# A change to a kernel

A Trainium2 kernel in raw Bass. Each change is traced through the code before it is run; then its result is given, and at the end why.

## The inputs

From the reference program:

~~~python
kernel_name = 'mk_decoder_postln_d2_seqx_r4_166b43'
~~~

The reference program's inputs, by name, type and shape:

~~~text
x: float32 [4, 512, 256]
ctx_768: float32 [4, 1024, 192]
L0_attn_w_attn: float32 [768, 256]
L0_attn_b_attn: float32 [768]
L0_attn_w_proj: float32 [256, 256]
L0_attn_b_proj: float32 [256]
L0_xattn_Wq: float32 [256, 256]
L0_xattn_bq: float32 [256]
L0_xattn_Wk: float32 [256, 192]
L0_xattn_bk: float32 [256]
L0_xattn_Wv: float32 [256, 192]
L0_xattn_bv: float32 [256]
L0_xattn_Wo: float32 [256, 256]
L0_xattn_bo: float32 [256]
L0_ffn_norm_gamma: float32 [256]
L0_ffn_slot_norm_gamma: float32 [256]
L0_ffn_slot_embeds: float32 [8, 128, 256]
L0_ffn_w1: float32 [8, 256, 1024]
L0_ffn_b1: float32 [8, 1024]
L0_ffn_w2: float32 [8, 1024, 256]
L0_ffn_b2: float32 [8, 256]
L1_attn_w_qkv: float32 [256, 768]
L1_attn_w_o: float32 [256, 256]
L1_xattn_wq: float32 [256, 256]
L1_xattn_bq: float32 [256]
L1_xattn_wk: float32 [192, 256]
L1_xattn_bk: float32 [256]
L1_xattn_wv: float32 [192, 256]
L1_xattn_bv: float32 [256]
L1_xattn_wo: float32 [256, 256]
L1_xattn_bo: float32 [256]
L1_ffn_ln1_g: float32 [256]
L1_ffn_ln1_b: float32 [256]
L1_ffn_ln2_g: float32 [256]
L1_ffn_ln2_b: float32 [256]
L1_ffn_Wq: float32 [256, 256]
L1_ffn_bq: float32 [256]
L1_ffn_Wk: float32 [256, 256]
L1_ffn_bk: float32 [256]
L1_ffn_Wv: float32 [256, 256]
L1_ffn_bv: float32 [256]
L1_ffn_Wp: float32 [256, 256]
L1_ffn_bp: float32 [256]
L1_ffn_gate_W: float32 [256, 8]
L1_ffn_gate_b: float32 [8]
L1_ffn_exp_W1: float32 [8, 256, 1024]
L1_ffn_exp_b1: float32 [8, 1024]
L1_ffn_exp_W2: float32 [8, 1024, 256]
L1_ffn_exp_b2: float32 [8, 256]
~~~

## The kernel

This version passes the check below. Parts that the changes do not touch are left out, as marked.

~~~python
from contextlib import ExitStack, contextmanager
import concourse.bass as bass
from concourse import mybir
import numpy as np
F32 = mybir.dt.float32
F32R = mybir.dt.float32r
BF16 = mybir.dt.bfloat16
U32 = mybir.dt.uint32
ALU = mybir.AluOpType
ACT = mybir.ActivationFunctionType
AX_X = mybir.AxisListType.X
P = 128
BATCH, SEQ, D = 4, 512, 256
T = BATCH * SEQ
NT = T // P
QT = SEQ // P
DK = D // P
CTX_SEQ, CTX_D = 1024, 192
CP = CTX_D // 2
CT = BATCH * CTX_SEQ
HEADS, HD = 16, 16
GH = 4
GROUPS = HEADS // GH
GD = GH * HD
NG = BATCH * GROUPS
EXPERTS, SLOTS, HID = 8, 128, 1024
HM = HID // P
TILES = 2 * T // P + EXPERTS - 1
# ... lines 29 to 31 left out
SHIFT_ROW = 96
SHIFT_END = SHIFT_ROW + 3
STACK = P
def wait_for(eng, sem, count):
    if isinstance(count, int) and count <= 0:
        return
    eng.wait_ge(sem, count)
class Core:
    def __init__(self, nc, ctx, args, out):
# ... lines 41 to 43 left out
        self.psum = ctx.enter_context(nc.psum_tensor("psum", [P, 8, BANK], F32))
    def sem(self, name):
        sem = self.stage_ctx.enter_context(self.nc.semaphore(name))
        self.stage_sems.append(sem)
        return sem
# ... lines 49 to 70 left out
    c.x_tok = c.keep("x_tok", [P, NT, D])
    c.xT = c.keep("xT", [P, DK, T])
    c.rows = c.keep("rows", [P, NT, D])
    c.ident = c.keep("ident", [P, P])
    c.ident_bf = c.keep("ident_bf", [P, P], BF16)
    c.mask_qk = c.keep("mask_qk", [P, P], BF16)
    c.mask_kq = c.keep("mask_kq", [P, P], BF16)
    c.eps = c.keep("eps", [P, 1])
# ... lines 79 to 109 left out
def stage_norm(c, name, src, tiles, layernorm=False, affine=None, rms=None, keep_tok=None, dstT=None, out=None):
    nc = c.nc
    with ExitStack() as ctx:
# ... lines 113 to 115 left out
        mean_var = sb("mean_var", [P, 2, tiles, 2])
        root = sb("root", [P, 2, tiles])
        rstd = sb("rstd", [P, 2, tiles])
        squares = sb("squares", [P, 2, D])
        gain = sb("gain", [P, D])
        bias = sb("bias", [P, D])
        if keep_tok is None and (affine or rms):
            keep_tok = sb("rows", [P, tiles, D])
        coef_in, dve, rooted = c.sem(f"{name}_coef_in"), c.sem(f"{name}_dve"), c.sem(f"{name}_rooted")
        rows_ready, turned, evacuated = c.sem(f"{name}_rows_ready"), c.sem(f"{name}_turned"), c.sem(f"{name}_evacuated")
        stored = c.sem(f"{name}_stored")
        passes = int(layernorm) + int(affine is not None)
        rows = keep_tok if (affine or rms) else src
        coefs = list(affine or ()) + ([rms] if rms else [])
        with nc.Block() as block:
# ... lines 131 to 204 left out
            def _(act):
                squared = 0
# ... lines 207 to 211 left out
                if rms:
                    if layernorm:
                        act.wait_ge(dve, 3 * tiles + 1)
                    for t in range(tiles):
                        if t >= 2:
                            act.wait_ge(evacuated, t - 1)
                        act.activation(squares[:, t % 2, :], src[:, t, :], ACT.Square,
                                       accum_out=root[:, n, t:t + 1]).then_inc(evacuated, 1)
# ... lines 220 to 223 left out
                    squared = tiles + 1
                if dstT is not None:
                    for u in range(tiles // QT * DK):
                        act.wait_ge(turned, u + 1)
                        act.activation(dstT[:, u % DK, u // DK * SEQ:u // DK * SEQ + SEQ], c.psum[:, u % 8, :],
                                       ACT.Copy).then_inc(evacuated, 1)
                    act.wait_ge(evacuated, squared + tiles // QT * DK)
EARLY = 2
# ... lines 232 to 237 left out
        at = slice(HD * blk, HD * (blk + 1))
# ... lines 239 to 242 left out
def shift_parts(v, s_shift, at, max_parts, row_max, rest, shift):
# ... lines 244 to 246 left out
    v.tensor_scalar(shift[:, :, 0], row_max[:, :], -1.0, None, ALU.mult).then_inc(s_shift, 1)
# ... lines 248 to 251 left out
    v.tensor_copy(shift[:, :, 1], rest[:, 0, :]).then_inc(s_shift, 1)
    v.wait_ge(s_shift, at + 4)
    v.tensor_tensor(rest[:, 1, :], rest[:, 0, :], shift[:, :, 1], ALU.subtract).then_inc(s_shift, 1)
    v.wait_ge(s_shift, at + 5)
    v.tensor_copy(shift[:, :, 2], rest[:, 1, :]).then_inc(s_shift, 1)
@staged
def stage_between(c, name, front=None, layernorm=False, affine=None, rms=None, copy_to=None, rows_to=None,
                  project=None, context=None, early=None, out=None, prefetch=()):
    nc, a = c.nc, c.args
    with ExitStack() as ctx:
        def sb(n, shape, dt=F32):
            return ctx.enter_context(nc.sbuf_tensor(f"{name}_{n}", shape, dt))
        def sem(n):
            return c.sem(f"{name}_{n}")
        CHUNKS = NT // QT
        rows = rows_to if (affine or rms) else c.x_tok
# ... lines 268 to 273 stand in the diff
            wo, bo, oT = sb("wo", [P, DK, D]), sb("bo", [P, D]), sb("oT", [P, 2, DK, P])
        if front and front[0] == "gather":
            _, share, place, results_dram = front
            gathered = sb("gathered", [P, NT, 2, D])
            got = [sem(f"got{t}") for t in range(NT)]
        if normed:
            stats, mean_var = sb("stats", [P, NT, 6]), sb("mean_var", [P, 2, NT, 2])
            root, rstd = sb("root", [P, 2, NT]), sb("rstd", [P, 2, NT])
        coefs = list(affine or ()) + ([rms] if rms else [])
        coef = [sb(f"coef{i}", [P, D]) for i in range(len(coefs))]
        squares = sb("squares", [P, 2, D]) if rms else None
        jobs, w_loads, no_bias = [], [], []
        jobs_before = [0] * (CHUNKS + 1)
        def add_jobs(n, what, src, rows_of, tiles, chunk, per):
            split, values = what
# ... lines 289 to 293 left out
                    jobs.append(("value", src, rows_of, tiles[-1][0], None, values[1], h, chunk * BANK, per))
        def weight_tiles(n, what, rows_of):
            split, values = what
# ... lines 297 to 308 left out
        if project:
            own_tiles = weight_tiles("own", project, P)
# ... lines 311 to 316 left out
            for n in range(CHUNKS):
# ... lines 318 to 322 left out
                jobs_before[n + 1] = len(jobs)
        if project:
            held = sb("held", [P, HELD, 2, BANK])
        JOB_BANKS = 3 if early else 4
        UNIT_BANKS = (2, 3, 7)
        unit_after = []
        if early:
# ... lines 330 to 336 stand in the diff
            max_parts = [sb(f"early_max{i}", [P, U]) for i in range(EARLY)]
            row_max, rest = sb("early_row_max", [P, GH * QT]), sb("early_rest", [P, 2, GH * QT])
        s_qk = [sem(f"early_in{i}") for i in range(EARLY)]
        unit_full, unit_read, s_shift = sem("early_full"), sem("early_read"), sem("early_shift")
        front_in, coef_in, w_in, ctx_in = sem("front_in"), sem("coef_in"), sem("w_in"), sem("ctx_in")
        zeroed, biased, copied = sem("zeroed"), sem("biased"), sem("copied")
        o_turned, o_read, projected, added = sem("o_turned"), sem("o_read"), sem("projected"), sem("added")
        measured, aggregated, rooted, inverted = sem("measured"), sem("aggregated"), sem("rooted"), sem("inverted")
        plain_done, rows_ready, squared, scaled = sem("plain_done"), sem("rows_ready"), sem("squared"), sem("scaled")
        turned, xT_ready = sem("turned"), sem("xT_ready")
        bank_full, head_done, bank_read = sem("bank_full"), sem("head_done"), sem("bank_read")
        stored, base = c.slot_stored, list(c.slot_count)
        halves, out_stored = sem("halves"), sem("out_stored")
        with nc.Block() as block:
            @block.sync
            def _(sp):
# ... lines 353 to 379 left out
                if out is not None:
# ... lines 381 to 384 left out
                    sp.wait_ge(out_stored, 16 * CHUNKS)
# ... lines 386 to 388 left out
            front_loads = 16 * (1 + (b_out is not None)) if front and front[0] == "output" else 0
            @block.gpsimd
            def _(pool):
                for tile in no_bias:
                    pool.memset(tile[:, :], 0.0).then_inc(zeroed, 1)
                if front and front[0] == "gather":
                    for t in range(NT):
                        for x in range(2):
                            pool.indirect_dma_start(gathered[:, t, x, :], None, results_dram[:, :],
                                                    bass.IndirectOffsetOnAxis(ap=place[:, x, t:t + 1], axis=0)
                                                    ).then_inc(got[t], 16)
                if front_loads == 32:
                    pool.wait_ge(front_in, front_loads)
                    for t in range(NT):
                        pool.tensor_tensor(c.x_tok[:, t, :], c.x_tok[:, t, :], bo[:, :], ALU.add).then_inc(biased, 1)
                if copy_to is not None:
                    for t in range(NT):
                        pool.wait_ge(plain_done, t // QT * QT + QT)
                        pool.tensor_copy(copy_to[:, t, :], c.x_tok[:, t, :]).then_inc(copied, 1)
            @block.tensor
            def _(pe):
                def output_of(n):
                    def turn(t):
                        wait_for(pe, o_read, t - 1)
                        for k in range(DK):
# ... lines 414 to 421 stand in the diff
                            turn(t + 1)
                        pe.wait_ge(o_read, t + 1)
                        wait_for(pe, added, t - 1)
                        for k in range(DK):
                            ins = pe.matmul(c.psum[:, FRONT_BANK + t % 2, 0:D], oT[:, t % 2, k, :], wo[:, k, :],
                                            start=k == 0, stop=k == DK - 1)
                        ins.then_inc(projected, 1)
                def combine_of(n):
                    for t in range(n * QT, n * QT + QT):
                        wait_for(pe, added, t - 1)
# ... lines 432 to 434 left out
                        ins.then_inc(projected, 1)
                def turn_rows(n):
                    if normed:
                        pe.wait_ge(rows_ready, QT * (n + 1))
                    for k in range(DK):
                        wait_for(pe, xT_ready, (n - 1) * DK + k + 1)
# ... lines 441 to 443 left out
                        ins.then_inc(turned, 1)
                def maximum_scores(w):
                    i, (j, qt, k0, width) = w // U, units[w % U]
                    if w % U == 0:
                        pe.wait_ge(s_qk[i], 128)
                    if w == 0 and front:
                        pe.wait_ge(added, NT)
                    wait_for(pe, unit_read, w - 2)
                    bank = UNIT_BANKS[w % 3]
# ... lines 453 to 458 left out
                def products(first, end):
                    for u in range(first, end):
# ... lines 461 to 464 left out
                        bank = JOB_BANK + u % JOB_BANKS
                        for half in range(1 if kind == "split" else 2):
                            for k in range(2):
                                if kind == "split":
                                    ins = pe.matmul(c.psum[:, bank, :], w[:, k, part * P:(part + 1) * P],
                                                    src[:, k, token:token + BANK], start=k == 0, stop=k == 1)
                                else:
                                    t = token + (2 * part + half) * P
                                    ins = pe.matmul(c.psum[:, bank, half * D:(half + 1) * D], src[:, k, t:t + P],
                                                    w[:, k, :], start=k == 0, stop=k == 1)
                        ins.then_inc(bank_full, 1)
                        for x in range(len(unit_after)):
                            if unit_after[x] == u:
# ... lines 478 to 485 stand in the diff
                            if n == 1:
                                pe.wait_ge(w_in, 16 * w_own)
                            pe.wait_ge(xT_ready, DK * n)
                            products(jobs_before[n - 1], jobs_before[n])
            @block.scalar
            def _(act):
                def heads(first, end):
                    for u in range(first, end):
                        kind, _, _, _, b, _, part, _, _ = jobs[u]
                        if kind == "split":
                            act.wait_ge(bank_full, u + 1)
                            if u >= HELD:
# ... lines 498 to 531 stand in the diff
                            wait_for(act, zeroed, len(no_bias))
                        else:
                            heads(jobs_before[n - 1], jobs_before[n])
            @block.vector
            def _(v):
# ... lines 537 to 543 left out
                def norms(n):
                    own = slice(n * QT, n * QT + QT)
                    tiles = range(n * QT, n * QT + QT)
                    for i, kind in enumerate(passes):
                        seq = n * len(passes) + i
                        if front and i == 0:
                            v.wait_ge(added, QT * (n + 1))
                        for t in tiles:
                            v.bn_stats(stats[:, t, :], c.x_tok[:, t, :]).then_inc(measured, 1)
                        v.wait_ge(measured, QT * (seq + 1))
                        for t in tiles:
                            v.bn_aggr(mean_var[:, i, t, :], stats[:, t, :]).then_inc(aggregated, 1)
                        v.wait_ge(aggregated, QT * (seq + 1))
                        v.wait_ge(rooted, n * (len(passes) + bool(rms)) + i + 1)
                        small(v.reciprocal(rstd[:, i, own], root[:, i, own]))
                        if kind == "plain":
                            for t in tiles:
                                v.tensor_scalar(c.x_tok[:, t, :], c.x_tok[:, t, :], mean_var[:, i, t, 0:1],
                                                rstd[:, i, t:t + 1], ALU.subtract, ALU.mult
                                                ).then_inc(plain_done if affine or rms else rows_ready, 1)
                            if affine or rms:
                                v.wait_ge(plain_done, QT * (n + 1))
                        else:
                            if n == 0:
                                v.wait_ge(coef_in, 32)
                            for t in tiles:
                                v.scalar_tensor_tensor(rows[:, t, :], c.x_tok[:, t, :], mean_var[:, i, t, 0:1],
                                                       coef[0][:, :], ALU.subtract, ALU.mult).then_inc(scaled, 1)
                            v.wait_ge(scaled, QT * (n + 1))
                            for t in tiles:
                                v.scalar_tensor_tensor(rows[:, t, :], rows[:, t, :], rstd[:, i, t:t + 1],
                                                       coef[1][:, :], ALU.mult, ALU.add).then_inc(rows_ready, 1)
                    if rms:
                        v.wait_ge(rooted, (n + 1) * (len(passes) + 1))
                        small(v.tensor_scalar(root[:, 1, own], root[:, 1, own], 1e-12, None, ALU.max))
                        small(v.reciprocal(rstd[:, 1, own], root[:, 1, own]))
                        small(v.tensor_scalar(rstd[:, 1, own], rstd[:, 1, own], float(D) ** 0.5, None, ALU.mult))
                        if n == 0:
                            v.wait_ge(coef_in, 16)
                        for t in tiles:
                            v.scalar_tensor_tensor(rows[:, t, :], c.x_tok[:, t, :], rstd[:, 1, t:t + 1], coef[0][:, :],
                                                   ALU.mult, ALU.mult).then_inc(rows_ready, 1)
# ... lines 586 to 594 left out
                def tails(first, end):
                    nonlocal heads
                    for u in range(first, end):
                        kind, _, _, _, b, _, part, _, _ = jobs[u]
                        bank = c.psum[:, JOB_BANK + u % JOB_BANKS, :]
                        if kind == "split":
                            heads += 1
                            v.wait_ge(head_done, heads)
                            v.scalar_tensor_tensor(held[:, u % HELD, 1, :].bitcast(F32R), bank, b[:, part:part + 1],
                                                   held[:, u % HELD, 0, :], ALU.add, ALU.subtract).then_inc(bank_read, 1)
                        else:
                            v.wait_ge(bank_full, u + 1)
                            if u >= HELD:
                                v.wait_ge(stored[u % HELD], base[u % HELD] + 16 * (u // HELD))
                            v.tensor_copy(held[:, u % HELD, 0, :].rearrange("p (g t d) -> p t g d", g=GROUPS, t=2),
                                          bank.rearrange("p (t g d) -> p t g d", t=2, g=GROUPS)).then_inc(bank_read, 1)
# ... lines 611 to 637 stand in the diff
                            wait_for(v, zeroed, len(no_bias))
                        else:
                            tails(jobs_before[n - 1], jobs_before[n])
def attention_plan(KT, units, causal):
    def queries(t):
        return SEQ - t * P if causal else SEQ
    slots = [(t, h) for t in range(KT) for h in range(2)]
    load = [2 * queries(t) + (queries(t) if h else 0) for t, h in slots]
    cost = [unit[3] + P for unit in units]
    plan, u = [], 0
    for s, (t, h) in enumerate(slots):
# ... lines 649 to 656 stand in the diff
        if s == 4:
            plan.append(("turn", -1, 0))
    return plan + [("unit", 2, v) for v in range(u, len(units))]
@staged
def stage_attention(c, name, q_dram, k_dram, v_dram, v_bias, o_tok, keys, causal):
    nc = c.nc
    KT = keys // P
    units = max_units(keys, causal)
    U = len(units)
# ... lines 666 to 675 stand in the diff
            same = [x for i, x in enumerate(ring_uses) if i % 3 == at % 3 and (body < n or i < at)]
            same = [x for x in same if exists(body, x)]
            if same:
                what, ahead, index = same[-1]
                return what, ahead + body - n, index
        return None
    with ExitStack() as ctx:
        def sb(n, shape, dt=F32):
            return ctx.enter_context(nc.sbuf_tensor(f"{name}_{n}", shape, dt))
        qs = [sb(f"q{i}", [STACK, GH, SEQ], F32R) for i in range(NB)]
        ks = [sb(f"k{i}", [STACK, GH, keys], F32R) for i in range(NB)]
        v_raw = [sb(f"v_raw{i}", [P, KT, GD]) for i in range(2)]
        v_aug = [sb(f"v_aug{i}", [P, KT, GH, 32]) for i in range(2)]
        bias = sb("v_bias", [P, D])
        probs = [sb(f"p{i}", [P, GH, SEQ]) for i in range(2)]
        max_parts = sb("max_parts", [P, U])
        row_max = sb("row_max", [P, GH * QT])
        rest = sb("rest", [P, 2, GH * QT])
        shift = sb("shift", [P, GH * QT, 3], BF16)
# ... lines 695 to 709 stand in the diff
            return t * P if causal else 0
        def ring_bank(event):
            return RING[ring_uses.index(event) % 3]
        with nc.Block() as block:
            def for_groups(eng, body):
# ... lines 715 to 721 left out
            def run_plan(eng, handlers):
                def body(n, b, r, like):
                    for event in plan:
                        what, ahead, index = event
                        if what in handlers and exists(like, event):
                            g = (r + ahead) % GROUPS
                            batch = b + (r + ahead - g) // GROUPS
                            handlers[what](n + ahead, batch, g, index, n, like, event)
                body(-1, -1, 3, -1)
                for_groups(eng, body)
                body(NG, BATCH, 0, NG)
# ... lines 733 to 739 stand in the diff
                                 ).then_inc(s_vin[r % 2], 16)
                if v_bias is not None:
                    sp.dma_start(bias[:, :], v_bias.partition_broadcast(P)).then_inc(s_bias, 16)
                for_groups(sp, body)
            @block.gpsimd
            def _(pool):
                steps = 0
# ... lines 747 to 760 stand in the diff
                    own = bias[:, r * GD:(r + 1) * GD].rearrange("p (j d) -> p j d", d=HD).unsqueeze(1)
# ... lines 762 to 767 stand in the diff
                def wait_bank(n, like, event):
                    found = bank_before(like, event)
                    if found is None:
                        return
# ... lines 772 to 785 stand in the diff
                    bank = ring_bank(event)
                    ins = pe.matmul(c.psum[:, bank, 0:width], qs[r][0:SHIFT_ROW, j, qt * P:(qt + 1) * P],
                                    ks[r][0:SHIFT_ROW, j, k0:k0 + width], start=True, stop=not causal)
                    if causal:
# ... lines 790 to 825 stand in the diff
                    q0 = first_query(t)
                    for j in range(GH):
                        ins = pe.matmul(c.psum[32 * j:32 * j + 32, PV_BANK, q0:SEQ], v_aug[r % 2][:, t, j, :],
                                        probs[t % 2][:, j, q0:SEQ], start=t == 0, stop=t == KT - 1)
                    ins.then_inc(s_pv, 1)
                def turn(g, b, r, _, n, like, event):
                    pe.wait_ge(s_osum, g + 1)
                    wait_bank(n, like, event)
                    for qt in range(QT):
# ... lines 835 to 862 stand in the diff
                    v.wait_ge(s_unit_full, (g - EARLY) * U + u + 1)
                    if u == 0:
                        wait_for(v, s_shift, SHIFT_STEPS * (g - EARLY))
                    v.reduce_max(max_parts[:, u:u + 1], c.psum[:, ring_bank(event), 0:units[u][3]],
# ... lines 867 to 873 stand in the diff
                    turned = c.psum[:, ring_bank(event), :].rearrange("p (a c) -> p a c", c=32)
                    wait_for(v, s_norm, 2 * g)
                    v.reciprocal(recip[:, :].unsqueeze(2), turned[:, :, HD:HD + 1]).then_inc(s_norm, 1)
                    v.wait_ge(s_norm, 2 * g + 1)
                    dst = o_tok[:, bass.ds(b * QT, QT), r * GD:(r + 1) * GD].rearrange("p q (j d) -> p q j d", d=HD)
# ... lines 879 to 885 stand in the diff
def stage_experts(c, name, w1, b1, w2, b2, tokens_of, eo):
    nc = c.nc
    with ExitStack() as ctx:
        def sb(n, shape, dt=F32):
            return ctx.enter_context(nc.sbuf_tensor(f"{name}_{n}", shape, dt))
        up = [sb(f"up{i}", [P, DK, HID]) for i in range(2)]
# ... lines 892 to 899 left out
        tiles = BANK // P
        UP_BANKS = 4
        with nc.Block() as block:
# ... lines 903 to 940 left out
            def _(act):
                def body(e, pair, r):
                    act.wait_ge(w_in[r], (pair + 1) * per_load)
                    wait_for(act, s_down, e * tiles)
                    for m in range(HM):
                        act.wait_ge(s_up, e * HM + m + 1)
                        act.activation(hidden[:, m, :], c.psum[:, m % UP_BANKS, :], ACT.Gelu,
                                       bias=up_bias[r][:, m:m + 1]).then_inc(s_gelu, 1)
# ... lines 949 to 977 left out
def stage_soft_routes(c, h_tok, slot_T, slots_T, combine):
    nc = c.nc
    with ExitStack() as ctx:
        def sb(n, shape, dt=F32):
            return ctx.enter_context(nc.sbuf_tensor(f"route_{n}", shape, dt))
        def sem(n):
            return c.sem(f"route_{n}")
# ... lines 985 to 990 left out
        DEEP, TURN_BANK = 3, 6
# ... lines 992 to 994 left out
        s_full, s_low, s_exp, s_inverse = sem("full"), sem("low"), sem("exp"), sem("inverse")
# ... lines 996 to 1000 left out
        with nc.Block() as block:
            @block.tensor
            def _(pe):
                def fill(i):
                    kind, b, n = jobs[i]
                    if i >= DEEP:
                        if i - DEEP in place:
                            pe.wait_ge(s_exp, place[i - DEEP] + 1)
                        else:
                            pe.wait_ge(s_slots, slots_before(i - DEEP) + 1)
                    if kind == "slots":
                        pe.wait_ge(s_out, max(place[x] for x in soft if jobs[x][:2] == ("dispatch", b)) + 1)
                    for h in range(banks(i)):
                        bank = c.psum[:, 2 * (i % DEEP) + h, :]
                        if kind == "dispatch":
                            for k in range(DK):
                                ins = pe.matmul(bank, slot_T[:, k, n * SLOTS:(n + 1) * SLOTS],
                                                c.xT[:, k, b * SEQ:(b + 1) * SEQ], start=k == 0, stop=k == DK - 1)
                        elif kind == "combine":
                            t = b * SEQ + n * P
                            for k in range(DK):
                                ins = pe.matmul(bank, c.xT[:, k, t:t + P], slot_T[:, k, h * BANK:(h + 1) * BANK],
                                                start=k == 0, stop=k == DK - 1)
                        else:
                            for q in range(QT):
                                ins = pe.matmul(bank, h_tok[:, b * QT + q, n * P:(n + 1) * P],
                                                dispatch[:, q, h * BANK:(h + 1) * BANK], start=q == 0, stop=q == QT - 1)
                    ins.then_inc(s_full, 1)
                def turn(i):
# ... lines 1030 to 1045 left out
            def _(v):
# ... lines 1047 to 1052 left out
                def scale(i):
# ... lines 1054 to 1057 left out
                    own = probs[:, n % DEEP, 0:banks(i), :]
# ... lines 1059 to 1065 left out
            def _(act):
                def exps(i):
# ... lines 1068 to 1106 left out
        share = keep("share", [P, NT, 2])
# ... lines 1108 to 1127 left out
def stage_routed_experts(c, up, up_in, down, down_in, expert_of, rows_dram, results_dram):
# ... lines 1129 to 1131 left out
    X_BANK, UP_BANK, TURN_BANK, DOWN_BANK = 0, 1, 3, 5
    with ExitStack() as ctx:
        def sb(n, shape, dt=F32):
            return ctx.enter_context(nc.sbuf_tensor(f"routed_{n}", shape, dt))
        def sem(n):
            return c.sem(f"routed_{n}")
        bias = sb("bias", [P, EXPERTS * HM])
# ... lines 1139 to 1148 left out
        FIRST, PAIRS = 5, (TILES - 1 - 5) // 2
# ... lines 1150 to 1272 left out
def stage_gate(c, gate_w, gate_b, down_b, gate_in, share, place, expert_of, block_in, h_tok, rows_dram,
               rows_filled, prefetch):
    nc, a = c.nc, c.args
    E = EXPERTS
# ... lines 1277 to 1279 left out
        def sem(n):
            return c.sem(f"gate_{n}")
        weight_T = c.xT[0:E, 0, :]
        logits, top = sb("logits", [P, NT, E]), sb("top", [P, NT, 8])
        at, at_f = sb("at", [P, NT, 8], U32), sb("at_f", [P, NT, 8])
# ... lines 1285 to 1288 left out
        both = sb("both", [P, NT, E], BF16)
        earlier = sb("earlier", [P, NT + 1, E], BF16)
        over = sb("over", [P, E, NT])
        count, tiles_of, last, first = sb("count", [P, E]), sb("tiles_of", [P, E]), sb("last", [P, E]), sb("first", [P, E])
# ... lines 1293 to 1296 left out
        s_full, s_dve, s_exp = sem("full"), sem("dve"), sem("exp")
# ... lines 1298 to 1419 left out
def build(nc, args, out, upto=99):
    with ExitStack() as ctx:
# ... lines 1422 to 1437 left out
        w, bias = a["L0_attn_w_attn"], a["L0_attn_b_attn"]
# ... lines 1439 to 1453 left out
        rows_filled = ctx.enter_context(nc.semaphore("rows_filled"))
        x_rows = a["x"].rearrange("b s d -> (b s) d")
        fills = [(rows_dram[at:min(at + T, TILES * P), :], x_rows[0:min(T, TILES * P - at), :], rows_filled)
                 for at in range(0, TILES * P, T)]
# ... lines 1458 to 1463 left out
        token_moe(c, dict(front=("output", c.rows, wp, bp)), block_in, dict(layernorm=True, out=out),
                  rows_dram, rows_filled)
# ... lines 1466 to 1471 left out
    for name, value in inputs.items():
# ... lines 1473 to 1486 left out
~~~

## The check

Each version is built for the chip and then run in the instruction-level simulator with its race detector on. The run must end, and the outputs must be finite and agree with the reference within bounds. A version can fail by a data race, a semaphore race, a deadlock, NaN or inf, wrong values, a read of memory that it has not written, or a refusal by the build. The simulator fills memory that was never written with NaN and refuses most reads of bytes that still belong to an earlier tile. The race detector takes semaphore waits and drains, with what follows from them, as order. Queue order serves between TensorE's matmuls and transposes, except in the row-tile case below; on another engine it does not order a compute instruction's write after an earlier compute instruction's read, whatever the distance. It also counts as data races, when nothing orders them, two engines on one PSUM bank and 32-partition quadrant, reads included; two matmuls from different row tiles of one tiling mode into one bank and quadrant; and two Pool instructions in which different Q7 cores both read or both write the same 16 partitions, the cores being counted from each operand's start partition. A wait on an engine's compute instruction covers its earlier compute instructions. Most reads of SBUF or PSUM bytes last written under another tensor's name are refused, padding included.

## Change 1, to the kernel above

~~~diff
--- before.py
+++ after.py
@@ -268,6 +268,7 @@
         passes = (["plain"] if layernorm else []) + (["affine"] if affine else [])
         normed = bool(passes or rms)
         TURN_BANK, FRONT_BANK, JOB_BANK = 0, 2, 4
+        fronts = [[0], [1, 2]] + [[n + 1] for n in range(2, CHUNKS - 1)] + [[], []]
         HELD = 4 if front and front[0] == "combine" else 8
         if front and front[0] == "output":
             _, o_tok, w_out, b_out = front
@@ -330,7 +331,7 @@
             q_dram, k_dram, keys, causal = early
             units = max_units(keys, causal)
             U = len(units)
-            first_job = jobs_before[CHUNKS - 2]
+            first_job = jobs_before[1] + 5
             unit_after = [first_job + w * (len(jobs) - first_job) // (EARLY * U) for w in range(EARLY * U)]
             qs = [sb(f"early_q{i}", [4 * HD, GH, SEQ], F32R) for i in range(EARLY)]
             ks = [sb(f"early_k{i}", [4 * HD, GH, keys], F32R) for i in range(EARLY)]
@@ -414,8 +415,7 @@
                             ins = pe.transpose(c.psum[:, TURN_BANK + t % 2, k * P:(k + 1) * P],
                                                o_tok[:, t, k * P:(k + 1) * P], c.ident[:, :])
                         ins.then_inc(o_turned, 1)
-                    if n >= 2:
-                        pe.wait_ge(xT_ready, (n - 1) * DK)
+                    wait_for(pe, xT_ready, (n - 2) * DK)
                     turn(n * QT)
                     for t in range(n * QT, n * QT + QT):
                         if t + 1 < n * QT + QT:
@@ -478,8 +478,9 @@
                                 maximum_scores(x)
                 wait_for(pe, front_in, front_loads)
                 for n in range(CHUNKS + 1):
-                    if n < CHUNKS and front and front[0] != "gather":
-                        (output_of if front[0] == "output" else combine_of)(n)
+                    for m in fronts[n]:
+                        if front and front[0] != "gather":
+                            (output_of if front[0] == "output" else combine_of)(m)
                     if n and out is None:
                         turn_rows(n - 1)
                         if project:
@@ -498,34 +499,44 @@
                                 act.wait_ge(stored[u % HELD], base[u % HELD] + 16 * (u // HELD))
                             act.activation(held[:, u % HELD, 0, :].bitcast(F32R), c.psum[:, JOB_BANK + u % JOB_BANKS, :],
                                            ACT.Identity, bias=b[:, part:part + 1]).then_inc(head_done, 1)
+                def output_turned(n):
+                    for t in range(n * QT, n * QT + QT):
+                        act.wait_ge(o_turned, t + 1)
+                        wait_for(act, projected, t - 1)
+                        act.activation(oT[:, t % 2, :, :],
+                                       c.psum[:, TURN_BANK + t % 2, 0:DK * P].rearrange("p (k n) -> p k n", k=DK),
+                                       ACT.Copy).then_inc(o_read, 1)
+                def rows_turned(n):
+                    for k in range(DK):
+                        act.wait_ge(turned, DK * n + k + 1)
+                        act.activation(c.xT[:, k, n * SEQ:(n + 1) * SEQ], c.psum[:, TURN_BANK + k, :],
+                                       ACT.Copy).then_inc(xT_ready, 1)
+                def roots(n):
+                    own = slice(n * QT, n * QT + QT)
+                    for i in range(len(passes)):
+                        act.wait_ge(aggregated, QT * (n * len(passes) + i + 1))
+                        act.activation(root[:, i, own], mean_var[:, i, own, 1], ACT.Sqrt,
+                                       bias=c.eps[:, :]).then_inc(rooted, 1)
+                    if rms:
+                        if layernorm:
+                            act.wait_ge(plain_done, QT * (n + 1))
+                        for t in range(n * QT, n * QT + QT):
+                            wait_for(act, squared, t - 1)
+                            act.activation(squares[:, t % 2, :], c.x_tok[:, t, :], ACT.Square,
+                                           accum_out=rstd[:, 1, t:t + 1]).then_inc(squared, 1)
+                        act.wait_ge(squared, QT * (n + 1))
+                        act.activation(root[:, 1, own], rstd[:, 1, own], ACT.Sqrt).then_inc(rooted, 1)
                 for n in range(CHUNKS + 1):
-                    if n < CHUNKS and front and front[0] == "output":
-                        for t in range(n * QT, n * QT + QT):
-                            act.wait_ge(o_turned, t + 1)
-                            wait_for(act, projected, t - 1)
-                            act.activation(oT[:, t % 2, :, :],
-                                           c.psum[:, TURN_BANK + t % 2, 0:DK * P].rearrange("p (k n) -> p k n", k=DK),
-                                           ACT.Copy).then_inc(o_read, 1)
+                    for m in fronts[n][:-1]:
+                        if front and front[0] == "output":
+                            output_turned(m)
+                        roots(m)
+                    if fronts[n] and front and front[0] == "output":
+                        output_turned(fronts[n][-1])
                     if n and out is None:
-                        for k in range(DK):
-                            act.wait_ge(turned, DK * (n - 1) + k + 1)
-                            act.activation(c.xT[:, k, (n - 1) * SEQ:n * SEQ], c.psum[:, TURN_BANK + k, :],
-                                           ACT.Copy).then_inc(xT_ready, 1)
-                    if n < CHUNKS:
-                        own = slice(n * QT, n * QT + QT)
-                        for i in range(len(passes)):
-                            act.wait_ge(aggregated, QT * (n * len(passes) + i + 1))
-                            act.activation(root[:, i, own], mean_var[:, i, own, 1], ACT.Sqrt,
-                                           bias=c.eps[:, :]).then_inc(rooted, 1)
-                        if rms:
-                            if layernorm:
-                                act.wait_ge(plain_done, QT * (n + 1))
-                            for t in range(n * QT, n * QT + QT):
-                                wait_for(act, squared, t - 1)
-                                act.activation(squares[:, t % 2, :], c.x_tok[:, t, :], ACT.Square,
-                                               accum_out=rstd[:, 1, t:t + 1]).then_inc(squared, 1)
-                            act.wait_ge(squared, QT * (n + 1))
-                            act.activation(root[:, 1, own], rstd[:, 1, own], ACT.Sqrt).then_inc(rooted, 1)
+                        rows_turned(n - 1)
+                    if fronts[n]:
+                        roots(fronts[n][-1])
                     if project:
                         if n == 0:
                             act.wait_ge(w_in, 16 * w_own)
@@ -611,27 +622,31 @@
                         for x in range(len(unit_after)):
                             if unit_after[x] == u:
                                 maximum(x)
+                def add_front(n):
+                    tiles = range(n * QT, n * QT + QT)
+                    if front[0] == "gather":
+                        for x in range(2):
+                            for t in tiles:
+                                if x == 0:
+                                    v.wait_ge(got[t], 32)
+                                else:
+                                    v.wait_ge(halves, t + 1)
+                                v.scalar_tensor_tensor(c.x_tok[:, t, :], gathered[:, t, x, :], share[:, t, x:x + 1],
+                                                       c.x_tok[:, t, :], ALU.mult, ALU.add
+                                                       ).then_inc(added if x else halves, 1)
+                        return
+                    for t in tiles:
+                        v.wait_ge(projected, t + 1)
+                        if front_loads == 32:
+                            v.wait_ge(biased, t + 1)
+                        v.tensor_tensor(c.x_tok[:, t, :], c.psum[:, FRONT_BANK + t % 2, 0:D], c.x_tok[:, t, :],
+                                        ALU.add).then_inc(added, 1)
                 for n in range(CHUNKS + 1):
-                    if n < CHUNKS:
-                        if front and front[0] == "gather":
-                            for x in range(2):
-                                for t in range(n * QT, n * QT + QT):
-                                    if x == 0:
-                                        v.wait_ge(got[t], 32)
-                                    else:
-                                        v.wait_ge(halves, t + 1)
-                                    v.scalar_tensor_tensor(c.x_tok[:, t, :], gathered[:, t, x, :], share[:, t, x:x + 1],
-                                                           c.x_tok[:, t, :], ALU.mult, ALU.add
-                                                           ).then_inc(added if x else halves, 1)
-                        elif front:
-                            for t in range(n * QT, n * QT + QT):
-                                v.wait_ge(projected, t + 1)
-                                if front_loads == 32:
-                                    v.wait_ge(biased, t + 1)
-                                v.tensor_tensor(c.x_tok[:, t, :], c.psum[:, FRONT_BANK + t % 2, 0:D], c.x_tok[:, t, :],
-                                                ALU.add).then_inc(added, 1)
+                    for m in fronts[n]:
+                        if front:
+                            add_front(m)
                         if normed:
-                            norms(n)
+                            norms(m)
                     if project:
                         if n == 0:
                             v.wait_ge(w_in, 16 * w_own)
@@ -649,8 +664,8 @@
         while u < len(units) and sum(cost[:u]) * sum(load) <= sum(load[:s]) * sum(cost):
             plan.append(("unit", 2, u))
             u += 1
-        if KT - 1 <= s < KT - 1 + GH:
-            plan.append(("shift", 1, s - KT + 1))
+        if s in (3, 5):
+            plan.append(("shift", 1, (s - 3) // 2))
         plan.append(("scores", 0, s))
         if h == 1:
             plan += [("values", 0, t - 1)] if t else [("values", -1, KT - 1), ("drain", -1, 0)]
@@ -666,10 +681,16 @@
     scale = 1.0 / float(HD) ** 0.5
     NB = 4
     PV_BANK, RING = 6, (4, 5, 7)
+    PAIRS = 2 * KT + 2
     plan = attention_plan(KT, units, causal)
-    ring_uses = [x for x in plan if x[0] in ("unit", "shift", "turn")]
+    ring_uses = [x for x in plan if x[0] in ("unit", "turn")]
     def exists(n, event):
         return (EARLY if event[0] == "unit" else 0) <= n + event[1] < NG
+    def pair_use(n, like, event):
+        own = [x for x in plan if x[0] in ("scores", "shift") and exists(like, x)].index(event)
+        return own if like < 0 else 2 + PAIRS * n + own
+    def pair_banks(like, event):
+        return 2 * (pair_use(like, like, event) % 2)
     def bank_before(n, event):
         at = ring_uses.index(event)
         for body in (n, n - 1, n - 2):
@@ -695,15 +716,14 @@
         o_sum = sb("o_sum", [P, SEQ])
         recip = sb("recip", [P, QT * GH])
         s_set, s_key_set = c.sem(f"{name}_set"), c.sem(f"{name}_key_set")
-        FILLS = (1, 3, 6, 8)
+        FILLS = (1, 4, 3, 6)
         s_bias = c.sem(f"{name}_v_bias")
         s_qk = [c.sem(f"{name}_qk_in{i}") for i in range(NB)]
         s_vin = [c.sem(f"{name}_v_in{i}") for i in range(2)]
         s_vaug = c.sem(f"{name}_v_aug")
         s_unit_full, s_unit_read = c.sem(f"{name}_unit_full"), c.sem(f"{name}_unit_read")
         s_shift = c.sem(f"{name}_shift")
-        s_row_full, s_row = c.sem(f"{name}_row_full"), c.sem(f"{name}_row")
-        s_score, s_exp = c.sem(f"{name}_score"), c.sem(f"{name}_exp")
+        s_pair_full, s_pair_read = c.sem(f"{name}_pair_full"), c.sem(f"{name}_pair_read")
         s_pv = c.sem(f"{name}_pv")
         s_osum, s_turn, s_norm = c.sem(f"{name}_o_sum"), c.sem(f"{name}_turn"), c.sem(f"{name}_norm")
         def first_query(t):
@@ -733,7 +753,8 @@
             @block.sync
             def _(sp):
                 def body(n, b, r, like):
-                    wait_for(sp, s_score, 2 * KT * (n - NB + 1))
+                    if not isinstance(n, int) or n >= NB:
+                        sp.wait_ge(s_pair_full, 2 + PAIRS * (n - NB + 1))
                     load_stacks(sp, qs[r], ks[r], n, q_dram, k_dram, s_qk[r])
                     wait_for(sp, s_vaug, n - 1)
                     sp.dma_start(v_raw[r % 2][:, :, :], v_dram[bass.ds(n, 1), :, :, :].rearrange("o p t d -> p (o t) d")
@@ -747,14 +768,16 @@
                 if v_bias is None:
                     pool.memset(bias[:, :], 0.0).then_inc(s_bias, 1)
                 pool.wait_ge(s_bias, 1 if v_bias is None else 16)
-                for i in range(NB):
-                    fills = [(qs[i][64:STACK, :, :].bitcast(F32), 0.0)]
-                    fills += [(v_aug[i][:, :, :, :], 1.0)] if i < 2 else []
-                    fills += [(ks[i][64:STACK, :, :].bitcast(F32), 1.0)] if i >= EARLY else []
-                    for ap, value in fills:
-                        pool.memset(ap, value).then_inc(s_set, 1)
-                        steps += 1
-                        pool.wait_ge(s_set, steps)
+                def fill(ap, value):
+                    nonlocal steps
+                    pool.memset(ap, value).then_inc(s_set, 1)
+                    steps += 1
+                    pool.wait_ge(s_set, steps)
+                def fill_queries(i):
+                    fill(qs[i][64:STACK, :, :].bitcast(F32), 0.0)
+                fill_queries(0)
+                fill(v_aug[0][:, :, :, :], 1.0)
+                fill_queries(2)
                 def body(n, b, r, like):
                     pool.wait_ge(s_vin[r % 2], 16 * (b * (GROUPS // 2) + r // 2 + 1))
                     wait_for(pool, s_pv, KT * (n - 1))
@@ -762,6 +785,11 @@
                     pool.tensor_tensor(v_aug[r % 2][:, :, :, 0:HD],
                                        v_raw[r % 2][:, :, :].rearrange("p t (j d) -> p t j d", d=HD),
                                        own.to_broadcast([P, KT, GH, HD]), ALU.add).then_inc(s_vaug, 1)
+                    if like == 0:
+                        pool.wait_ge(s_vaug, 1)
+                        fill_queries(1)
+                        fill(v_aug[1][:, :, :, :], 1.0)
+                        fill_queries(3)
                 for_groups(pool, body)
             @block.tensor
             def _(pe):
@@ -772,14 +800,13 @@
                     what, ahead, index = found
                     if what == "unit":
                         pe.wait_ge(s_unit_read, (n + ahead - EARLY) * U + index + 1)
-                    elif what == "turn":
+                    else:
                         pe.wait_ge(s_norm, 2 * (n + ahead + 1))
-                    else:
-                        pe.wait_ge(s_row, GH * (n + ahead) + index + 1)
                 def unit(g, b, r, u, n, like, event):
                     if u == 0:
                         if like + 2 < NB:
                             pe.wait_ge(s_set, FILLS[like + 2])
+                            pe.wait_ge(s_key_set, like + 3)
                         pe.wait_ge(s_qk[r], 128 * (b + 1))
                     wait_bank(n, like, event)
                     j, qt, k0, width = units[u]
@@ -790,36 +817,37 @@
                         ins = pe.matmul(c.psum[:, bank, qt * P:(qt + 1) * P], c.ident_bf[:, :],
                                         c.mask_qk[:, :], start=False, stop=True)
                     ins.then_inc(s_unit_full, 1)
-                def shift_row(g, b, r, j, n, like, event):
+                def shift_rows(g, b, r, h, n, like, event):
                     early = like + 1 < EARLY
                     source = c.early_shift[like + 1] if early else shift
-                    if j == 0 and not early:
+                    if h == 0 and not early:
                         pe.wait_ge(s_shift, SHIFT_STEPS * (g - EARLY + 1))
-                    wait_bank(n, like, event)
-                    for qt in range(QT):
-                        ins = pe.matmul(c.psum[SHIFT_ROW:SHIFT_END, ring_bank(event), qt * P:(qt + 1) * P],
-                                        source[:, j * QT + qt, :], c.ident_bf[:, :], start=True, stop=True)
-                    ins.then_inc(s_row_full, 1)
+                    use = pair_use(n, like, event)
+                    wait_for(pe, s_pair_read, use - 1)
+                    for j in range(2 * h, 2 * h + 2):
+                        bank = pair_banks(like, event) + j % 2
+                        for qt in range(QT):
+                            ins = pe.matmul(c.psum[SHIFT_ROW:SHIFT_END, bank, qt * P:(qt + 1) * P],
+                                            source[:, j * QT + qt, :], c.ident_bf[:, :], start=True, stop=True)
+                    ins.then_inc(s_pair_full, 1)
                 def scores(g, b, r, s, n, like, event):
                     t, h = s // 2, s % 2
-                    if t == 0:
-                        if like < EARLY and h == 0:
-                            pe.wait_ge(s_set, FILLS[like])
-                            pe.wait_ge(s_key_set, like + 1)
-                            pe.wait_ge(s_qk[r], 128 * (b + 1))
-                        pe.wait_ge(s_row, GH * g + 2 * h + 2)
-                    wait_for(pe, s_exp, 2 * KT * g + s - 1)
+                    if s == 0 and like < EARLY:
+                        pe.wait_ge(s_set, FILLS[like])
+                        pe.wait_ge(s_key_set, like + 1)
+                        pe.wait_ge(s_qk[r], 128 * (b + 1))
+                    pe.wait_ge(s_pair_read, pair_use(n, like, event) - 1)
                     q0 = first_query(t)
                     for j in range(2 * h, 2 * h + 2):
-                        bank = 2 * (s % 2) + j % 2
+                        bank = pair_banks(like, event) + j % 2
                         ins = pe.matmul(c.psum[:, bank, q0:SEQ], ks[r][0:STACK, j, t * P:(t + 1) * P],
                                         qs[r][0:STACK, j, q0:SEQ], start=True, stop=not causal)
                         if causal:
                             ins = pe.matmul(c.psum[:, bank, q0:q0 + P], c.ident_bf[:, :], c.mask_kq[:, :],
                                             start=False, stop=True)
-                    ins.then_inc(s_score, 1)
+                    ins.then_inc(s_pair_full, 1)
                 def values(g, b, r, t, n, like, event):
-                    pe.wait_ge(s_exp, 2 * KT * g + 2 * t + 2)
+                    pe.wait_ge(s_pair_read, pair_use(g, like + event[1], ("scores", 0, 2 * t + 1)) + 1)
                     if t == 0:
                         pe.wait_ge(s_vaug, g + 1)
                         wait_for(pe, s_osum, g)
@@ -835,28 +863,30 @@
                         ins = pe.transpose(c.psum[:, ring_bank(event), qt * P:(qt + 1) * P],
                                            o_sum[:, qt * P:(qt + 1) * P], c.ident[:, :])
                     ins.then_inc(s_turn, 1)
-                run_plan(pe, {"unit": unit, "shift": shift_row, "scores": scores, "values": values, "turn": turn})
+                run_plan(pe, {"unit": unit, "shift": shift_rows, "scores": scores, "values": values, "turn": turn})
             @block.scalar
             def _(act):
-                def shift_row(g, b, r, j, n, like, event):
-                    if j == 0 and like + 1 < EARLY:
+                def shift_rows(g, b, r, h, n, like, event):
+                    if h == 0 and like + 1 < EARLY:
                         act.wait_ge(s_set, FILLS[like + 1])
-                    act.wait_ge(s_row_full, GH * g + j + 1)
-                    act.activation(qs[r][SHIFT_ROW:SHIFT_END, j, :], c.psum[SHIFT_ROW:SHIFT_END, ring_bank(event), :],
-                                   ACT.Copy).then_inc(s_row, 1)
+                    act.wait_ge(s_pair_full, pair_use(n, like, event) + 1)
+                    first = pair_banks(like, event)
+                    act.activation(qs[r][SHIFT_ROW:SHIFT_END, 2 * h:2 * h + 2, :],
+                                   c.psum[SHIFT_ROW:SHIFT_END, first:first + 2, :], ACT.Copy).then_inc(s_pair_read, 1)
                 def exps(g, b, r, s, n, like, event):
                     t, h = s // 2, s % 2
                     q0 = first_query(t)
-                    act.wait_ge(s_score, 2 * KT * g + s + 1)
+                    first = pair_banks(like, event)
+                    act.wait_ge(s_pair_full, pair_use(n, like, event) + 1)
                     wait_for(act, s_pv, KT * g + t - 1)
                     act.activation(probs[t % 2][:, 2 * h:2 * h + 2, q0:SEQ],
-                                   c.psum[:, 2 * (s % 2):2 * (s % 2) + 2, q0:SEQ], ACT.Exp,
-                                   scale=scale).then_inc(s_exp, 1)
+                                   c.psum[:, first:first + 2, q0:SEQ], ACT.Exp,
+                                   scale=scale).then_inc(s_pair_read, 1)
                 def drain_outputs(g, b, r, _, n, like, event):
                     act.wait_ge(s_pv, KT * (g + 1))
                     wait_for(act, s_turn, g)
                     act.activation(o_sum[:, :], c.psum[:, PV_BANK, :], ACT.Copy).then_inc(s_osum, 1)
-                run_plan(act, {"shift": shift_row, "scores": exps, "drain": drain_outputs})
+                run_plan(act, {"shift": shift_rows, "scores": exps, "drain": drain_outputs})
             @block.vector
             def _(v):
                 def unit(g, b, r, u, n, like, event):
@@ -867,7 +897,7 @@
                                  axis=AX_X).then_inc(s_unit_read, 1)
                     if u == U - 1:
                         v.wait_ge(s_unit_read, U * (g - EARLY + 1))
-                        wait_for(v, s_row_full, GH * g)
+                        v.wait_ge(s_pair_full, pair_use(n, like, ("shift", 1, 1)) + 1)
                         shift_parts(v, s_shift, SHIFT_STEPS * (g - EARLY), max_parts, row_max, rest, shift)
                 def normalise(g, b, r, _, n, like, event):
                     v.wait_ge(s_turn, g + 1)
@@ -879,7 +909,7 @@
                     v.tensor_tensor(dst, turned[:, :, 0:HD].rearrange("p (q j) d -> p q j d", j=GH),
                                     recip[:, :].rearrange("p (q j) -> p q j", j=GH).unsqueeze(3)
                                     .to_broadcast([P, QT, GH, HD]), ALU.mult).then_inc(s_norm, 1)
-                for i in range(EARLY):
+                for i in range(NB):
                     v.memset(ks[i][64:STACK, :, :].bitcast(F32), 1.0).then_inc(s_key_set, 1)
                 run_plan(v, {"unit": unit, "turn": normalise})
 @staged
~~~

### Trace

1. Hunks in order.
   - `fronts`: new chunk schedule.
   - `first_job`: moved to `jobs_before[1] + 5`.
   - `output_of`: its `xT_ready` wait becomes `(n - 2) * DK` (banks 0, 1).
   - PE, ACT and DVE chunk loops of `stage_between`: regrouped around `fronts`.
   - Attention plan: two "shift" events at s = 3 and 5, moved from ring banks 4, 5, 7 to the pair banks 0–3.
   - `FILLS`, Pool fills and key memsets: reordered.
   - `s_row_full`, `s_row`, `s_score` and `s_exp`: merged into `s_pair_full` and `s_pair_read`.
   - SP reload wait and DVE shift wait: recounted.

2. `fronts` with CHUNKS = 16/4 = 4: `[[0],[1,2],[3],[],[]]`, length 5, which matches `range(CHUNKS + 1)`. PE runs fronts 0, 1, 2, rows 0, front 3, rows 1, rows 2, rows 3.
   - ACT at n = 1 runs turned(1), roots(1), turned(2), rows_turned(0), roots(2).
   - DVE at n = 1 runs add(1), norms(1), add(2), norms(2), tails.
   - Can these block each other? PE in front 2 needs `o_read` from turned(2). ACT reaches it after roots(1), which needs `aggregated` from norms(1), which needs only front 1. rows_turned(0) needs PE's rows 0, after front 2 and `rows_ready` 4. No cycle.
   - Counts of `rooted`, `aggregated` and `squared` still rise in chunk order 0, 1, 2, 3.

3. Banks 0 and 1 alternate between output transposes and row turns.
   - Fronts 1 and 2 precede any row turn, so their waits of -2 and 0 are rightly skipped. Front 3 waits `xT_ready` 2, which is rows 0 evacuated.
   - Rows 0 after front 2: each tile passed `pe.wait_ge(o_read, t + 1)`, so ACT has finished reading both banks. The same holds for rows 1 after front 3. Rows 2 waits counts 3 and 4.
   - With `out` set and an output front, the wait would never be met; the removed wait had the same need of `xT_ready`, and the printed final call with `out` reaches `token_moe`, whose interior is left out.

4. Early units now begin in chunk 1's jobs, at n = 2. They use banks 2, 3 and 7.
   - Does a front still use 2 or 3? Front 3 is issued before those products, and unit 0 has `pe.wait_ge(added, NT)`. DVE runs add(3) before tails of chunk 1, so 16 is reachable. Jobs have banks 4–6 when `early` is set.
   - Unit w waits `unit_read` w - 2, the reader of w - 3, right for three banks. DVE performs `maximum(x)` behind the tail of the same job, so it does not wait for a later job.
   - The data are groups 0 and 1, both of batch 0, whose queries come from chunk 0. PE waits `s_qk[i]` 128. The SP lines that issue those loads are left out; if they came behind a later job's store this would hang, but nothing printed shows that.

5. Pair numbering. KT = 4 gives PAIRS = 10; KT = 8 gives 18. The prologue has shift uses 0 and 1 (scores of body -1 do not exist). Body n starts at 2 + PAIRS·n with order s0, s1, s2, shift0, s3, s4, shift1, s5 and so on.
   - PAIRS is even, so bank parity depends on the place in the body alone.
   - The last body has no shifts; it numbers 0 to 2KT - 1, contiguous. `exists(like, ...)` supplies this, and `values` from the epilogue asks with like - 1, the last body's numbering.

6. Bank reuse: PE before use u waits `s_pair_read` u - 1, meaning use u - 2 was read. First score, use 2, waits 1; use 3 waits 2. ACT handles shifts and scores in the same plan order, so the count names the right reader.
   - The removed `s_row` wait: does a score see its shift row? Group 0, s0 waits 1 (heads 0, 1 copied); s1 waits 2 (heads 2, 3). Group g > 0: s0 waits 1 + PAIRS·g. Shift1 of g completes at count 2 + PAIRS·(g-1) + 7, which is below it because PAIRS ≥ 10. The dropped wait is covered.
   - `values` waits pair_use(scores 2t+1) + 1, hence both halves' exps.

7. The shift copy: ACT reads `c.psum[96:99, first:first+2, :]`, 3×2×512, into `qs[r][96:99, 2h:2h+2, :]`, the same shape. Each matmul fills 128 columns of one bank with `start=True`; four fill the bank. The Trainium skill's PSUM page says a start clears bits, not data, over the written quadrant, so earlier quarters keep their values. The older score readers of these qs rows precede the later PE increment that ACT awaits.

8. Fill counts: qs0 = 1, v_aug0 = 2, qs2 = 3, then in body 0 qs1 = 4, v_aug1 = 5, qs3 = 6. `FILLS = (1, 4, 3, 6)` matches by index.
   - Pool's body 0 depends on v loads only, so ACT's wait for 4 at shift0 of body 0 is met. v_aug1 is filled and waited before Pool's body 1 adds into it.
   - Are ones in `ks[2]` and `ks[3]` set before reads? DVE writes all four; units wait `s_key_set` 3 and 4. Scores of those groups follow on PE. For qs2, ACT's later shift write is ordered through PE unit, `s_unit_full`, `s_shift`, PE shift, `s_pair_full`.

9. SP reload of group n waits 2 + PAIRS·(n - 3), exactly through the last score of group n - 4. Constant n < 4 is skipped. DVE's overwrite of `shift` waits the second shift of the same body, which read the older values; the next group's shift waits `s_shift`.
   - Could that DVE wait block PE before shift1? The last causal unit needs about 91% of cost, while load before s = 5 is 4992/6400 = 78%; it comes later. For uniform 1024 keys it is 31/32, later still.
   - A missing "shift" event would fail the index lookup, yet a unit exists only for n + 2 < NG, so the shift exists.

10. The ring now holds units and turns only; `bank_before` searches the filtered list and the `else` branch can only be a turn, waiting `s_norm` 2(g + 1). ACT's exps wait on `s_pv` for values issued behind earlier scores, so the inserted shifts close no cycle.

11. No fault was found. The riskiest new access is the score matmul reading shift rows without its own semaphore, closed by `pe.wait_ge(s_pair_read, pair_use(n, like, event) - 1)`. The left-out SP load lines are the remaining doubt. The forecast is a pass.

Verdict before the run: it passes the check (chance of passing: 83 in 100).

### Result

The version passed the check.

## Why change 1 passed

A near version failed with a data race:

~~~text
RaceCondition: Serialization hazard (Pool instruction with Q7 core 4 writing SBUF partitions 64-79 then Pool instruction with Q7 core 0 writing SBUF partitions 64-79): the earlier instruction is Pool instruction #19 and engine Pool is only synchronized with Pool instructions through #17 when the current instruction issues; two Q7 cores both reading, or both writing, the same 16 SBUF partitions at the same time can corrupt data and hang the Pool engine (seen on trn2 hardware). Make the Pool engine wait for the earlier instruction's completion before it issues the current one.
Earlier instruction:
[cut]
~~~

From that version to this one:

~~~diff
--- before.py
+++ after.py
@@ -787,4 +787,5 @@
                                        own.to_broadcast([P, KT, GH, HD]), ALU.add).then_inc(s_vaug, 1)
                     if like == 0:
+                        pool.wait_ge(s_vaug, 1)
                         fill_queries(1)
                         fill(v_aug[1][:, :, :, :], 1.0)
~~~

The easiest place to break is Pool's body 0. Before the change every fill ran ahead of the loop, each followed by `pool.wait_ge(s_set, steps)`. Now `fill_queries(1)` follows the `pool.tensor_tensor(v_aug[r % 2]...` that increments `s_vaug`.

The deciding rule is in the message and the stated check: two Pool instructions in which different Q7 cores write the same 16 partitions need a completion wait. Cores are counted from the operand's start partition. The add starts at partition 0, so core 4 writes 64–79. The memset of `qs[1][64:STACK, ...]` starts at 64, so core 0 writes 64–79. The tensors differ, but the partitions are the same. The Trainium skill's GPSIMD page likewise says that consecutive Pool instructions are no barrier between cores.

`pool.wait_ge(s_vaug, 1)` orders the pair. The near version differs by that line alone, and its message reports core 4 then core 0 writing 64–79. The cut message does not print instruction #19; it is likely this add.

In the other direction, `fill` waits on `s_set` after every memset, so body 1's add follows a finished fill. Body 1's add has the same start as body 0's, hence the same cores. The pass shows that the checker accepts this; a run on a chip is not run.

The trace in hindsight. Steps 5 to 8 closed the new pair counts and fill counts, and those recount correctly: 10 or 18 uses per body, and `FILLS = (1, 4, 3, 6)`. The real risk, Q7 cores shifted by a start at partition 64, was never examined. Step 8 says "Pool's body 0 depends on v loads only"; it also waits `s_vaug` 1, which its own add supplies, so no blocking follows.

Step 11 named the score matmul as riskiest, while the tested hazard lay on Pool. Step 9's "91%" and "31/32" rest on `max_units`, whose body is not printed. Step 4's load order and step 3's remark on `out` rest on left-out lines. The pass settles these doubts for the simulated run.

To carry over. When a memset starting at partition 64 is moved behind a Pool instruction starting at partition 0, count the Q7 cores from each operand's start and look for a completion wait between the two, even if the tensors differ.
